# A change to a kernel

A Trainium2 kernel in raw Bass. Each change is traced through the code before it is run; then its result is given, and at the end why.

## The inputs

The reference program's inputs, by name, type and shape:

~~~text
L0_attn_x: float32 [4, 1024, 128]
L0_attn_Wq: float32 [128, 128]
L0_attn_bq: float32 [128]
L0_attn_Wk: float32 [128, 128]
L0_attn_bk: float32 [128]
L0_attn_Wv: float32 [128, 128]
L0_attn_bv: float32 [128]
L0_attn_Wo: float32 [128, 128]
L0_attn_bo: float32 [128]
L0_attn_J_attn: float32 [16, 8, 8]
L0_attn_lambda_attn: float32 []
L0_ffn_centroids: float32 [8, 128]
L0_ffn_gamma: float32 [8, 128]
L0_ffn_beta: float32 [8, 128]
L0_ffn_W1: float32 [8, 512, 128]
L0_ffn_b1: float32 [8, 512]
L0_ffn_W2: float32 [8, 128, 512]
L0_ffn_b2: float32 [8, 128]
L0_c: float32 [4, 128]
L0_wmod: float32 [128, 768]
~~~

## The kernel

This version passes the check below. Parts that the changes do not touch are left out, as marked.

~~~python
import concourse.bass as bass
from concourse import mybir
from contextlib import ExitStack
F32 = mybir.dt.float32
BF16 = mybir.dt.bfloat16
I32 = mybir.dt.int32
ALU = mybir.AluOpType
ACT = mybir.ActivationFunctionType
AX = mybir.AxisListType
B, S, D = 4, 1024, 128
H, HD = 16, 8
E, FF = 8, 512
P = 128
TB = S // P
NT = B * TB
# ... lines 16 to 22 left out
BODY_ROWS = (B - 1) * S
PHASES = ((0, (BODY_ROWS + E * (P - 1)) // P, BODY_ROWS + P, 0),
# ... lines 25 to 33 left out
ROWW = 3 * D + 1
SLOT_ROWS = PHASES[1][3] + E * PHASES[1][2]
U = 8
def build(nc, x, Wq, bq, Wk, bk, Wv, bv, Wo, bo, J, lam, cent, gamma, beta, W1, b1, W2, b2, c, wmod, out):
    ctx = ExitStack()
    with ctx:
        def sb(name, shape, dt=F32):
            return ctx.enter_context(nc.sbuf_tensor(name, shape, dt))
        def sem(name):
            return ctx.enter_context(nc.semaphore(name))
# ... lines 44 to 49 left out
        by_expert = dram("by_expert", [SLOT_ROWS, ROWW])
        w_turned = dram("w_turned", [P, 2 * E * FF])
        X = sb("X", [P, NT, D])
# ... lines 53 to 67 left out
        MB = sb("MB", [P, B, 4, D])
# ... lines 69 to 97 left out
        XS = [half.rearrange("p (r d) -> p r d", r=U)[:, k, :] for half in xs_halves for k in range(U)]
        XSI = [half.bitcast(I32).rearrange("p (r d) -> p r d", r=U)[:, k, :] for half in xs_halves for k in range(U)]
        NX = len(XS)
# ... lines 101 to 104 left out
        YS = Aap[:, 13824:14848].rearrange("p (r d) -> p r d", r=U)
# ... lines 106 to 113 left out
        NUM, DEN, AT, H2f = (T32[:, k, :] for k in range(4))
        H2 = H2f.rearrange("p (t d) -> p t d", d=D)
        PAY = Bap[:, 5120:5120 + TB * ROWW].rearrange("p (t w) -> p t w", w=ROWW)
        PAYI = Bap[:, 5120:5120 + TB * ROWW].bitcast(I32).rearrange("p (t w) -> p t w", w=ROWW)
# ... lines 118 to 120 left out
        after = sb("after", [P, P], BF16)
        iotai = sb("iotai", [P, 96], I32)
        iota_f = sb("iota_f", [P, 96])
        iota_e, iota_t, iota_n = iota_f[:, 0:E], iota_f[:, 0:SLOT_TILES], iota_f[:, 48:48 + NT + 1]
        token = sb("token", [P, NT], I32)
        DENP = sb("DENP", [P, P])
        rt = sb("rt", [P, 4, TB, E])
        rs = sb("rs", [P, 4, TB])
# ... lines 129 to 131 left out
        slot = sb("slot", [P, TB], I32)
        pad_slot = sb("pad_slot", [P, E], I32)
        pad_row = sb("pad_row", [P, ROWW])
# ... lines 135 to 137 left out
        tw = Bap[:, 0:E * (NT + 1)].rearrange("p (e t) -> p e t", e=E)
        tv = Bap[:, 512:512 + SPLIT * (E - 1)].rearrange("p (t e) -> p t e", e=E - 1)
        tu = Bap[:, 800:800 + SPLIT * (E - 1)].rearrange("p (t e) -> p t e", e=E - 1)
        ts = Bap[:, 1100:1100 + 5 * SPLIT].rearrange("p (k t) -> p k t", k=5)
        PS = ctx.enter_context(nc.psum_tensor("PS", [P, 8, HALF], F32))
        ps2 = lambda k: PS[:, k:k + 2, :].rearrange("p a b -> p (a b)")
        (w_in, rows_in, bias_in, j_in, consts_ok, pool_chain, dve_chain, post_chain, cols_ps, cols_ok,
         silu_e, silu_ok, mod_ps, mod_ok, modT_ok, wT_ps, wT_ok, xn_ok, ht_ok, q32_ok, tanh_ok, k32_ok,
         j32_ok, first_ok, split_step, split_ok, split0_q, split0_step, split0_ok, parts0_out, pool_turn,
# ... lines 147 to 159 stand in the diff
        xs_in = [sem(f"xs_in{k}") for k in range(NX)]
        y_out = [sem(f"y_out{k}") for k in range(U)]
        block = ctx.enter_context(nc.Block())
        UNITS = [(qc, kb) for qc in range(2) for kb in range(4 * qc + 4)]
        NU = len(UNITS)
        DIAG = [u for u, (qc, kb) in enumerate(UNITS) if kb >= 4 * qc]
        HALF_END = {max(u for u, (qc, _) in enumerate(UNITS) if qc == q): q for q in range(2)}
# ... lines 167 to 181 left out
        PREP_AT = tuple(9 + 2 * k for k in range(len(PREP)))
# ... lines 183 to 201 left out
        D_COST = dict(denominators=870, attended=1090, stats_x0=800, stats_x1=800, norm_x0=800, norm_x1=800, scale_h=1090,
                      shift_h=1090, stats_h0=800, stats_h1=800, norm_h0=800, norm_h1=800, weigh=80)
# ... lines 204 to 235 left out
        BODIES = dict(first=schedule(True, False, False), middle=schedule(True, True, False), last=schedule(False, True, True))
        N0 = len(FIRST)
        PER = BODIES["middle"][1]
        N1 = N0 + BODIES["first"][1]
        N_END = N1 + (B - 2) * PER + BODIES["last"][1]
        def use(body, b, i):
            return N0 + i if body == "first" else N1 + (b - 1) * PER + i
        def banks(seq):
            at, had, out_ = 0, [None] * 4, []
            for i, (kind, k) in enumerate(seq):
                wide = 2 if kind == "m" and wide_chunk(k) or k == "C" else 1
                at += at % wide
                mine = [(at + w) % 4 for w in range(wide)]
                before = [had[m] for m in mine if had[m] is not None]
# ... lines 250 to 254 left out
        BANKS = {body: banks([(it[2], it[5]) for items in groups for it in items if it[2] != "D"])
                 for body, (groups, _) in BODIES.items()}
        FIRST_BANKS = banks([(kind, k) for kind, _, k in FIRST])
        TAIL_BANKS = ((0, None), (1, None), (0, 0), (1, 1), (0, 2), (0, 4))
        CLAMPED = "the table holds sums of flags and rows that a minimum keeps inside the regions"
        TILES = range(SLOT_TILES)
# ... lines 261 to 274 stand in the diff
        def freed(body, b, i):
            before = BANKS[body][i][1]
            return use(body, b, 0) + MB_ if before is None else use(body, b, before) + 1 + MB_
        def unit_of(body, g, kind, k):
            return next(it[1] for it in BODIES[body][0][g] if it[2] == kind and it[5] == k) // HG + 1
        T_FIRST = FIRST.index(("T", 0, 0))
        assert (NU * HG) % SB_ == 0 and NU % EB == 0
        TENSORS = ((0, q_parts, 0), (2, k_parts, HD), (1, k_parts, 0), (3, q_parts, HD))
        PARTS_OUT = 12 * 16
        @block.sync
        def _(sp):
            sp.dma_start(X[:, 0:TB, :], x[0].rearrange("(t p) d -> p t d", p=P)).then_inc(x_in[0], 16)
# ... lines 287 to 289 left out
            for b in range(1, B):
                sp.dma_start(X[:, b * TB:(b + 1) * TB, :], x[b].rearrange("(t p) d -> p t d", p=P)).then_inc(x_in[b], 16)
            sp.wait_ge(pool_chain, 1)
            for h in range(H):
                sp.dma_start(JB[h * HD:(h + 1) * HD, h * HD:(h + 1) * HD], J[h]).then_inc(j_in, 16)
# ... lines 295 to 313 left out
            def prepared(b):
                sp.wait_ge(stored, b + 1)
                sp.sem_inc(sp_turn, 1)
                sp.wait_ge(va_ok, b + 1)
                sp.sem_inc(sp_turn, 1)
            for n, (k, dst, off) in enumerate(TENSORS):
# ... lines 320 to 323 left out
                for j in range(3):
                    sp.dma_start(dst[0, :, j, off:off + HD, :], T16[:, k, j, :]).then_inc(parts0_out, 16)
# ... lines 326 to 328 left out
            for k in range(2):
                sp.wait_ge(w_ev, 8 * k + 8)
                sp.dma_start(w_turned[:, k * E * FF:(k + 1) * E * FF], WTs[:, k * E * FF:(k + 1) * E * FF]).then_inc(w_out, 16)
            send_maxima(0, T_FIRST)
            sp.wait_ge(w_out, 32)
            for g in range(2, NG):
                load_group(0, g)
            def by_head(b):
                return o_raw[bass.ds(b, 1), :, :, :].rearrange("a g (h r) q -> (a g h) r q", h=HG)
            def load_denominators(b):
                for half in range(2):
                    sp.wait_ge(ot_out[half], ((b + 1) * NG + 1) * 16)
                sp.dma_start(DENP[:, :], by_head(b)[:, HD, :].rearrange("k (t q) -> k t q", t=TB)).then_inc(den_in, 16)
# ... lines 342 to 348 stand in the diff
                    sp.wait_ge(stored, B)
                    sp.wait_ge(sent, b + 1)
# ... lines 351 to 357 stand in the diff
                if body != "first":
                    load_denominators(b - 1)
                for g in range(NG):
                    store_half(b, g, 0)
                    if body == "last" and g == 0:
                        store_reciprocals(b - 1)
                        load_outputs(b - 1)
                    if body != "last" or g + 1 < NG:
                        t_use = next(it[0] for it in BODIES[body][0][g] if it[2] == "T")
# ... lines 367 to 369 left out
                    if g == 1 and body == "middle":
                        load_outputs(b - 1)
                    if body == "last" and g == 2:
                        begin(0)
                    store_half(b, g, 1)
                    if body == "last" and g == 2:
                        sp.wait_ge(pv_ok, (b * NG + g + 1) * NU + EB)
                        for n in range(U):
                            load_tile(n)
                    if g == 0 and body == "middle":
                        store_reciprocals(b - 1)
                    if body != "last" and g:
                        for place in (0, 1) if g == 1 else (g,):
                            sp.wait_ge(pv_ok, (b * NG + place + 1) * NU + EB)
                            load_group(b + 1, place)
# ... lines 385 to 403 stand in the diff
                    _, got = nc.values_load_multi_w_load_instructions(tile_row[0:1, n:gulp_at[n]], engines=[mybir.EngineType.SP], min_val=0,
# ... lines 405 to 410 stand in the diff
            attention(B - 1, "last")
            sp.wait_ge(pv_ok, GROUPS * NU + EB)
# ... lines 413 to 424 stand in the diff
                sp.wait_ge(y_out[n % U], (n - NX) // U * 16 + 16)
                load_tile(n)
        @block.gpsimd
        def _(pool):
            g = nc.gpsimd
            g.memset(ident[:, :], 0.0)
# ... lines 431 to 436 left out
            g.iota(iotai[:, 0:48], [[1, 48]], base=0, channel_multiplier=0)
            g.iota(iotai[:, 48:48 + NT + 1], [[P, NT + 1]], base=0, channel_multiplier=0)
            g.iota(iotai[:, 81:82], [[0, 1]], base=0, channel_multiplier=1)
            g.iota(token[:, :], [[P, NT]], base=0, channel_multiplier=1)
            g.memset(pad_row[:, 0:3 * D], 0.0)
            g.iota(pad_row[:, 3 * D:3 * D + 1].bitcast(I32), [[0, 1]], base=B * S, channel_multiplier=1).then_inc(pool_chain, 1)
# ... lines 443 to 445 left out
            g.affine_select(out=mask[:, S - P:S], in_=mask[:, S - P:S], compare_op=ALU.is_ge, fill=-BIG, base=0,
# ... lines 447 to 453 left out
            g.memset(VA.rearrange("p g t h w -> p (g t h) w")[:, :, HD:VW], 1.0).then_inc(pool_chain, 1)
# ... lines 455 to 457 left out
            def ones(r):
                if r:
                    pool.wait_ge(ones_ok, r)
                g.memset(stacks[KROWS:MROWS, r, 1, :, :], 1.0).then_inc(ones_ok, 1)
            ones(0)
            ones(1)
            pool.wait_ge(ones_ok, 2)
            def split(b, n, done_sem):
                k = TENSORS[n][0]
                pool.wait_ge(first_ok, b * 4 + n + 1)
                a = T32[:, k, :]
                g.tensor_tensor(a, a, T16[:, k, 0, :], ALU.subtract).then_inc(split_step, 1)
                done = 2 * n if isinstance(b, int) and b == 0 else b * 8 - 6 + 2 * n
                pool.wait_ge(split_step, done + 1)
                g.tensor_tensor(T16[:, k, 1, :], a, zero[:, 0:1].to_broadcast([P, S]), ALU.add).then_inc(split_step, 1)
                pool.wait_ge(split_step, done + 2)
                g.tensor_tensor(T16[:, k, 2, :], a, T16[:, k, 1, :], ALU.subtract).then_inc(done_sem, 1)
            split(0, 0, split0_q)
            pool.wait_ge(parts0_out, PARTS_OUT)
            pool.sem_inc(stored, 1)
            def fold_beta():
                pool.wait_ge(beta_in, 16)
                pool.wait_ge(w_ev, 8)
                w1 = W1r.rearrange("p (e c) d -> p e c d", c=FC)
                beta_b = OT[:, :, :].rearrange("p a q -> p (a q)").rearrange("p (e o d) -> p e o d", e=E, o=1).to_broadcast([P, E, FC, D])
                g.tensor_tensor(w1, w1, beta_b, ALU.mult).then_inc(b1_step, 1)
                n, half = 1, D // 2
                while half:
                    pool.wait_ge(b1_step, n)
                    g.tensor_tensor(W1r[:, :, 0:half], W1r[:, :, 0:half], W1r[:, :, half:2 * half], ALU.add).then_inc(b1_step, 1)
                    n, half = n + 1, half // 2
                pool.wait_ge(b1_step, n)
                g.tensor_tensor(b1p[:, :], W1r[:, :, 0], cols[:, 0:E * FC], ALU.add).then_inc(b1_ok, 1)
            fold_beta()
            pool.wait_ge(b1_ok, 1)
            pool.wait_ge(w_out, 32)
            ones(2)
            ones(3)
            pool.wait_ge(ones_ok, NG)
            def residual(b):
                pool.wait_ge(xn_ok, b + 1)
                pool.sem_inc(pool_turn, 1)
                xb = X[:, bass.ds(b * TB, TB), :]
                g.tensor_tensor(xb, xb, ga_bo[:, bass.ds(b, 1), :].to_broadcast([P, TB, D]), ALU.add).then_inc(res_ok, 1)
            def split_batch(b):
                for n, (k, dst, off) in enumerate(TENSORS):
                    split(b, n, split_ok)
                    pool.wait_ge(split_ok, b * 4 + n - 3)
                    pool.sem_inc(pool_turn, 1)
# ... lines 507 to 511 left out
                pool.sem_inc(stored, 1)
            def row_sums(b):
                over = lambda k: MB[:, bass.ds(b, 1), k, :].to_broadcast([P, TB, D])
                pool.wait_ge(h2_ok, b + 1)
                pool.sem_inc(pool_turn, 1)
                g.tensor_tensor(PAY[:, :, D:2 * D], H2, over(3), ALU.mult).then_inc(pool_step, 1)
                pool.wait_ge(pool_step, b * 4 + 1)
                pool.sem_inc(pool_turn, 1)
                g.tensor_tensor(PAY[:, :, D:2 * D], PAY[:, :, D:2 * D], X[:, bass.ds(b * TB, TB), :], ALU.add).then_inc(pool_step, 1)
                g.tensor_tensor(PAYI[:, :, 3 * D], token[:, bass.ds(b * TB, TB)], iotai[:, 0:1].to_broadcast([P, TB]), ALU.add)\
                    .then_inc(pool_step, 1)
            def row_factors(b):
                over = lambda k: MB[:, bass.ds(b, 1), k, :].to_broadcast([P, TB, D])
                pool.wait_ge(alpha_ok, b + 1)
                pool.sem_inc(pool_turn, 1)
                g.tensor_tensor(PAY[:, :, 2 * D:3 * D], rs[:, 2, :].unsqueeze(2).to_broadcast([P, TB, D]), over(3), ALU.mult)\
                    .then_inc(pool_step, 1)
            def scatter_rows(b):
                pool.wait_ge(pool_step, b * 4 + 4)
                pool.sem_inc(pool_turn, 1)
                pool.wait_ge(slots_ok, b + 1)
                pool.sem_inc(pool_turn, 1)
                pool.wait_ge(pay_ok, b + 1)
                pool.sem_inc(pool_turn, 1)
                for t in range(TB):
                    g.indirect_dma_start(by_expert, bass.IndirectOffsetOnAxis(ap=slot[:, t:t + 1], axis=0), PAY[:, t, :], None)\
                        .then_inc(sorted_out, 16)
            def send_rows(b):
                row_sums(b)
                row_factors(b)
                scatter_rows(b)
                pool.wait_ge(sorted_out, (b + 1) * TB * 16)
                pool.sem_inc(sent, 1)
            pool.sem_inc(sent, 1)
            pool.wait_ge(mod_ok, 1)
            residual(0)
            split_batch(1)
            with pool.Fori(2, B) as b:
                split_batch(b)
# ... lines 551 to 566 stand in the diff
        def _(act):
            a = nc.scalar
            row = lambda v: v.rearrange("(a n) -> a n", a=1)
            for r0, src in ((0, b1.rearrange("e (c f) -> (e c) f", f=P)), (32, gamma), (40, beta), (48, cent), (56, c),
                            (60, row(bq)), (61, row(bk))):
                act.dma_start(rows[r0:r0 + src.shape[0], :], src).then_inc(rows_in, 16)
            act.dma_start(bv_b[:, :], row(bv).to_broadcast([P, D])).then_inc(bias_in, 16)
            act.dma_start(bo_b[:, :], row(bo).to_broadcast([P, D])).then_inc(bias_in, 16)
            act.dma_start(lam_c[:, :], row(lam).to_broadcast([P, 1])).then_inc(bias_in, 16)
            act.dma_start(b2_b[:, :], row(b2.rearrange("e d -> (e d)")).to_broadcast([P, E * D])).then_inc(bias_in, 16)
            act.wait_ge(cols_ok, 1)
            a.activation(silu[:, 0, :], cols[:, 56:60], ACT.Exp, scale=-1.0).then_inc(silu_e, 1)
            act.dma_start(W1r, W1.rearrange("e (c f) d -> f (e c) d", f=P)).then_inc(w1_in, 16)
            act.dma_start(OT[:, :, :].rearrange("p a q -> p (a q)"), row(beta.rearrange("e d -> (e d)")).to_broadcast([P, E * D])).then_inc(beta_in, 16)
            act.dma_start(W2r.rearrange("p (e c) f -> p e (c f)", e=E), W2.rearrange("e d n -> d e n")).then_inc(w2_in, 16)
            act.wait_ge(modT_ok, 1)
            act.sem_inc(exp_ok, SB_)
            act.sem_inc(ot_ok, 1)
            for half in range(2):
                act.sem_inc(ot_out[half], 16)
            def tanh_q(b):
                act.wait_ge(q32_ok, b + 1)
                if not (isinstance(b, int) and b == 0):
                    act.wait_ge(stored, b)
                if not isinstance(b, int):
                    act.wait_ge(sent, b - 1)
                a.activation(T32[:, 4, :], T32[:, 0, :], ACT.Tanh, scale=HD ** 0.5).then_inc(tanh_ok, 1)
# ... lines 594 to 605 left out
            def sigmoid(b):
                act.wait_ge(best_ok, b + 1)
                a.activation(rs[:, 1, :], rs[:, 0, :], ACT.Tanh, scale=0.5).then_inc(alpha_t, 1)
# ... lines 609 to 620 left out
            for k in range(16):
                act.wait_ge(w_tr, k + 1)
                src, dst = PS[:, 4 + k % 4, :], WTs[:, k * HALF:(k + 1) * HALF]
                if k < E:
                    a.activation(dst, src, ACT.Identity, scale=cols[:, 32 + k:33 + k]).then_inc(w_ev, 1)
                else:
                    a.activation(dst, src, ACT.Copy).then_inc(w_ev, 1)
            act.wait_ge(b1_ok, 1)
# ... lines 629 to 653 left out
            def begin_tiles():
                act.wait_ge(tiles_ok, 1)
                act.wait_ge(w_back, 32)
# ... lines 657 to 659 left out
            def read_experts(n):
                if n == SPLIT:
                    act.wait_ge(tiles_ok, 2)
                if n in gulp_at:
                    _, got = nc.values_load_multi_w_load_instructions(tile_e[0:1, n:gulp_at[n]], engines=[mybir.EngineType.Activation], min_val=0,
                                                                      max_val=E - 1, skip_runtime_bounds_check_because=CLAMPED)
                    for k, value in enumerate(got):
                        expert[n + k] = value
            def weights(n):
                if n >= 3:
                    act.wait_ge(h_ps, n - 2)
                a.activation(W1C[n % 3], W1T[:, bass.ds(expert[n] * FF, FF)], ACT.Copy).then_inc(w1_ok, 1)
# ... lines 672 to 675 left out
            def hidden(n):
                act.wait_ge(h_ps, n + 1)
                if n >= 3:
                    act.wait_ge(y_ps, n - 2)
# ... lines 680 to 682 left out
                last.then_inc(hr_ok, 1)
# ... lines 684 to 694 left out
        def _(pe):
            t_ = nc.tensor
            mm = t_.matmul
            pe.sem_inc(pv_ok, EB)
# ... lines 699 to 736 left out
            def after_attention(b, step, bank):
# ... lines 738 to 746 left out
                elif step[0] == "H":
                    if half == 0:
                        pe.wait_ge(h2_ok, b + 1)
# ... lines 750 to 765 left out
            def maximum(kind, g, k, free, bank, loads, group):
# ... lines 767 to 783 left out
                for i, h in enumerate(heads):
                    place, at = bank + i // per_bank(t), i % per_bank(t) * n
# ... lines 786 to 794 left out
            def turn_weights(k):
                if k % 8 == 0:
                    pe.wait_ge((w1_in, w2_in)[k // 8], 16)
                if k == 0:
                    pe.wait_ge(mod_ok, 1)
                if k >= 4:
                    pe.wait_ge(w_ev, k - 3)
                for j in range(4):
                    last = t_.transpose(PS[:, 4 + k % 4, j * P:(j + 1) * P], (W1r if k < 8 else W2r)[:, k % 8 * 4 + j, :], ident[:, :])
                last.then_inc(w_tr, 1)
# ... lines 805 to 822 left out
            pe.wait_ge(ones_ok, 2)
            pe.wait_ge(w_ev, 16)
            def attention(b, body):
                trail = []
                for g in range(NG):
                    gi = b * NG + g
                    todo = BODIES[body][0][g]
                    for u, (qc, kb) in enumerate(UNITS):
                        if u == 0:
                            pe.wait_ge(m_in, (gi + 1) * HG * 16)
                            if body == "first" and g == 2:
                                pe.wait_ge(ones_ok, NG)
# ... lines 835 to 860 left out
            pe.wait_ge(w_back, 32)
            pe.wait_ge(tiles_ok, 1)
            expert = {}
            def read_experts(n):
                if n == SPLIT:
                    pe.wait_ge(tiles_ok, 2)
                if n in gulp_at:
                    _, got = nc.values_load_multi_w_load_instructions(tile_e[0:1, n:gulp_at[n]], engines=[mybir.EngineType.PE], min_val=0,
                                                                      max_val=E - 1, skip_runtime_bounds_check_because=CLAMPED)
                    for k, value in enumerate(got):
                        expert[n + k] = value
            def turn(n):
                pe.wait_ge(xs_in[n % NX], (n // NX + 1) * 16)
                if n >= 2:
                    pe.wait_ge(xt_ok, n - 1)
                t_.transpose(PS[:, (2, 5)[n % 2], 0:P], XS[n % NX][:, 0:D], ident[:, :]).then_inc(xsT_ps, 1)
            def up(n):
                pe.wait_ge(xt_ok, n + 1)
                pe.wait_ge(w1_ok, n + 1)
                if n >= 2:
                    pe.wait_ge(hr_ok, n - 1)
# ... lines 882 to 884 left out
                last.then_inc(h_ps, 1)
            def down(n):
                read_experts(n)
                pe.wait_ge(hr_ok, n + 1)
                if n >= 2:
                    pe.wait_ge(ys_step, 2 * n - 3)
# ... lines 891 to 893 left out
                last.then_inc(y_ps, 1)
# ... lines 895 to 912 left out
        def _(dve):
# ... lines 914 to 919 left out
            def tt(o, a, b_, op):
                return v.tensor_tensor(o, a, b_, op)
# ... lines 922 to 945 left out
            dve.sem_inc(max_used, MB_)
# ... lines 947 to 957 left out
            v.tensor_copy(silu_b[:, :, :], silu[:, 3, :].unsqueeze(2).to_broadcast([P, B, P])).then_inc(silu_ok, 1)
# ... lines 959 to 976 left out
            v.tensor_scalar(modT[:, 1, :], PS[:, 2, B:2 * B], 1.0, None, ALU.add).then_inc(modT_ok, 1)
            dve.wait_ge(modT_ok, 1)
            def conditioning():
# ... lines 980 to 988 left out
                tt(ga_bo[:, :, :], MB[:, :, 0, :], bo_b[:, :].unsqueeze(1).to_broadcast([P, B, D]), ALU.mult).then_inc(mod_ok, 1)
                dve.wait_ge(mod_ok, 1)
            def norm_row(b, t):
                if t == 0 and (not isinstance(b, int) or b):
                    dve.wait_ge(stored, b)
                if t == 0 and not isinstance(b, int):
                    dve.wait_ge(sent, b - 1)
# ... lines 996 to 998 left out
            def projected(b, step, bank):
# ... lines 1000 to 1002 left out
                later = not isinstance(b, int) or b > 0
                if what == "X":
                    v.tensor_scalar(HT[:, part], src, modT[:, 1, bass.ds(b, 1)], modT[:, 0, bass.ds(b, 1)], ALU.mult, ALU.add)\
                        .then_inc(max_used, 1)
                elif what == "Q":
                    v.tensor_scalar(T32[:, 0, part], src, HD ** -0.5, bqs[:, :], ALU.mult, ALU.add).then_inc(max_used, 1)
                elif what == "K":
                    v.tensor_scalar(T32[:, 1, part], src, cols[:, 61:62], None, ALU.add).then_inc(max_used, 1)
                elif what == "J":
                    v.tensor_copy(T32[:, 3, part], src).then_inc(max_used, 1)
                else:
# ... lines 1014 to 1016 left out
                    for g in range(NG):
                        last = tt(VA[:, g, half * 4:half * 4 + 4, :, 0:HD],
                                  src[:, 0:HALF].rearrange("p (t g h w) -> p g t h w", t=4, g=NG, h=HG)[:, g],
                                  bv_b[:, g * HG * HD:(g + 1) * HG * HD].rearrange("p (h w) -> p h w", h=HG).unsqueeze(1)
                                  .to_broadcast([P, 4, HG, HD]), ALU.add)
# ... lines 1022 to 1031 stand in the diff
            AT_NORM_X = AT_ROOT_X + MOMENTS
            AT_SCALE, AT_STATS_H, AT_ROOT_H = AT_NORM_X + 1, AT_NORM_X + 2, AT_NORM_X + 3
            AT_NORM_H = LINKS = AT_ROOT_H + MOMENTS
            RANK, PLACE, ROUTE_LINKS = 4, 5, 7
            def half_stats(src, half):
                for t in range(half * 4, half * 4 + 4):
# ... lines 1038 to 1040 left out
            def half_norm(b, dst, src, half):
                for t in range(half * 4, half * 4 + 4):
                    last = v.tensor_scalar(dst(t), src(t), ln2[:, 0, t:t + 1], ln2[:, 7, t:t + 1], ALU.subtract, ALU.mult)
                return last
            x_tile = lambda b: lambda t: X[:, bass.ds(b * TB + t, 1), :].rearrange("p a d -> p (a d)")
            h_tile = lambda t: H2[:, t, :]
            row_tile = lambda t: PAY[:, t, 0:D]
            def only_dve(b, step):
                if step == "denominators":
                    dve.wait_ge(den_in, (b + 1) * 16)
                    dve.sem_inc(dve_turn, 1)
                    v.reciprocal(DENP[:, :], DENP[:, :]).then_inc(den_ok, 1)
                elif step == "attended":
                    dve.wait_ge(num_in, (b + 1) * 2 * 16)
                    tt(AT[:, :], NUM[:, :], DEN[:, :], ALU.mult).then_inc(at_ok, 1)
# ... lines 1056 to 1062 left out
                elif step == "scale_h":
                    linked(b, AT_SCALE)
                    tt(H2, H2, over(b, 2), ALU.mult).then_inc(post_chain, 1)
                elif step == "shift_h":
                    linked(b, AT_SCALE + 1)
                    tt(H2, H2, over(b, 1), ALU.add).then_inc(h2_ok, 1)
                elif step in ("stats_h0", "stats_h1"):
                    dve.wait_ge(h2_ok, b + 1)
                    dve.sem_inc(dve_turn, 1)
                    half_stats(h_tile, int(step[-1]))
                elif step in ("norm_h0", "norm_h1"):
                    linked(b, AT_NORM_H)
                    last = half_norm(b, row_tile, h_tile, int(step[-1]))
                    if step[-1] == "1":
                        last.then_inc(pay_ok, 1)
                elif step[0] in ("root_x", "root_h"):
                    n = (AT_ROOT_X if step[0] == "root_x" else AT_ROOT_H) + step[1]
                    linked(b, n)
                    moment_step(step[1], L2, stat2).then_inc(post_chain, 1)
                elif step[0] == "best":
                    best(b, step[1])
                elif step[0] == "place":
                    place_rows(b, step[1])
                elif step == "pads":
# ... lines 1087 to 1093 stand in the diff
                    v.tensor_scalar(rs[:, 2, :], rs[:, 1, :], 0.5, 0.5, ALU.mult, ALU.add).then_inc(alpha_ok, 1)
            flat = lambda r: r.rearrange("p t d -> p (t d)")
            sc, cand, onehot, rank = (rt[:, k, :, :] for k in range(4))
            col = lambda r: r.unsqueeze(2).to_broadcast([P, TB, E])
            def best(b, n):
                if n == 0:
                    v.tensor_reduce(rs[:, 0, :], sc, AX.X, ALU.max).then_inc(best_ok, 1)
                    return
                if n == 1:
                    dve.wait_ge(best_ok, b + 1)
                    dve.sem_inc(dve_turn, 1)
                    last = tt(cand, sc, col(rs[:, 0, :]), ALU.is_ge)
                else:
                    after_routing(b, n - 1)
                if n == 2:
                    last = v.scalar_tensor_tensor(cand, cand, -float(E), iota_e.unsqueeze(1).to_broadcast([P, TB, E]), ALU.mult, ALU.add)
                elif n == 3:
                    last = v.tensor_reduce(rs[:, 3, :], cand, AX.X, ALU.min)
                elif n == 4:
                    last = tt(onehot, cand, col(rs[:, 3, :]), ALU.is_equal)
                if n == 5:
                    v.tensor_copy(ohb[:, :], flat(onehot)).then_inc(oh_ok, 1)
                else:
                    last.then_inc(route_chain, 1)
            def place_rows(b, n):
                if n == 0:
                    after_routing(b, RANK + 1)
                    tt(rank, rank, onehot, ALU.mult).then_inc(route_chain, 1)
                    return
                after_routing(b, PLACE + n)
                if n == 1:
                    v.tensor_reduce(rs[:, 3, :], rank, AX.X, ALU.add).then_inc(route_chain, 1)
                else:
                    v.tensor_copy(slot[:, :], rs[:, 3, :]).then_inc(slots_ok, 1)
            def tile_table(phase):
                first, tiles, region_rows, offset = PHASES[phase]
                tw_, tv_, tu_ = tw, tv[:, 0:tiles, :], tu[:, 0:tiles, :]
                iota_ = iota_t[:, 0:tiles]
                many, total, region, step_row = (ts[:, k, 0:E] for k in range(4))
                rows_, ones_ = ts[:, 3, 0:tiles], ts[:, 4, 0:tiles]
                link(v.scalar_tensor_tensor(many, iota_e, -float(region_rows), base[:, :], ALU.mult, ALU.add))
                if offset:
# ... lines 1136 to 1151 stand in the diff
                link(v.tensor_scalar(rows_, rows_, region[:, 0:1], None, ALU.add))
                link(v.tensor_scalar(rows_, rows_, base[:, E - 1:E], None, ALU.min))
                v.tensor_copy(tile_row[:, first:first + tiles], rows_).then_inc(tiles_ok, 1)
# ... lines 1155 to 1160 stand in the diff
                    if half == 0:
                        dve.wait_ge(res_ok, b + 1)
                        dve.sem_inc(dve_turn, 1)
                    rows_ = flat(X[:, bass.ds(b * TB + half * 4, 4), :])
                    tt(rows_, rows_, PS[:, bank, :], ALU.add).then_inc(max_used, 1)
                elif step[0] == "H":
                    v.tensor_copy(AT[:, half * HALF:(half + 1) * HALF], PS[:, bank, :]).then_inc(max_used, 1)
                elif step == "S":
                    v.tensor_copy(flat(sc), PS[:, bank, 0:TB * E]).then_inc(max_used, 1)
                else:
                    tt(rank, PS[:, bank, 0:TB * E].rearrange("p (t e) -> p t e", e=E),
                       base[:, :].unsqueeze(1).to_broadcast([P, TB, E]), ALU.add)
                    tt(few[:, :], PS[:, bank + 1, 0:E], base[:, :], ALU.add).then_inc(route_chain, 1)
                    after_routing(b, RANK + 1)
                    v.tensor_copy(base[:, :], few[:, :]).then_inc(max_used, 1)
            def maximum(kind, place, k, index, bank, group):
# ... lines 1177 to 1180 left out
                if kind == "R":
                    reduced(group, k, bank)
                    dve.wait_ge(max_used, index + 1 + MB_)
                    dve.sem_inc(h2t_ok if k == "H1" else dve_turn, 1)
                    return
                if kind == "P":
                    projected(group, PREP[k], bank)
                    signal = dict(X1=ht_ok, Q1=q32_ok, K1=k32_ok, J1=j32_ok, V1=va_ok).get(PREP[k])
                    if signal is not None:
                        dve.wait_ge(max_used, index + 1 + MB_)
                        dve.sem_inc(signal, 1)
# ... lines 1192 to 1200 left out
                if t >= 4:
                    h = heads[0]
                    dve.sem_inc(dve_turn, 1)
                    src = src.rearrange("p a q -> p (a q)")[:, 0:n]
                    v.tensor_tensor_reduce(out=src, in0=src, in1=mask[:, S - n:S], scale=1.0, scalar=-3e38, op0=ALU.add, op1=ALU.max,
                                           accum_out=maxima[:, place, h * TB + t:h * TB + t + 1]).then_inc(max_used, 1)
                else:
# ... lines 1208 to 1211 left out
                    v.tensor_reduce(block_max[:, place % 2, heads[0]:heads[-1] + 1, t, 0:t + 1],
                                    src.rearrange("p h (c q) -> p h c q", q=P), AX.X, ALU.max).then_inc(max_used, 1)
                if k == NM - 1:
                    dve.wait_ge(max_used, index + 1 + MB_)
                    v.tensor_reduce(maxima[:, place, :].rearrange("p (h t) -> p h t", h=HG)[:, :, 0:4], block_max[:, place % 2, :, :, :], AX.X, ALU.max)\
                        .then_inc(row_max, 1)
                    dve.wait_ge(row_max, group + 1)
# ... lines 1219 to 1226 left out
                    tt(mparts[:, :, 2, :], rest, mparts[:, :, 1, :], ALU.subtract).then_inc(m_parts_ok, 1)
            for t in range(TB):
                norm_row(0, t)
            def split0(n):
# ... lines 1231 to 1234 left out
                tt(a, a, T16[:, k, 0, :], ALU.subtract).then_inc(split0_step, 1)
# ... lines 1236 to 1238 left out
                tt(T16[:, k, 2, :], a, T16[:, k, 1, :], ALU.subtract).then_inc(split0_ok, 1)
# ... lines 1240 to 1246 left out
            def attention(b, body):
                for g in range(NG):
                    for n, (i, _, kind, place, ahead, k) in enumerate(BODIES[body][0][g]):
                        maximum(kind, place, k, use(body, b, i), BANKS[body][i][0] if kind != "D" else None,
# ... lines 1251 to 1254 left out
            attention(0, "first")
# ... lines 1256 to 1259 left out
            def read_experts(n):
                if n == SPLIT:
                    dve.wait_ge(tiles_ok, 2)
                if n in gulp_at:
                    _, got = nc.values_load_multi_w_load_instructions(tile_e[0:1, n:gulp_at[n]], engines=[mybir.EngineType.DVE], min_val=0,
                                                                      max_val=E - 1, skip_runtime_bounds_check_because=CLAMPED)
                    for k, value in enumerate(got):
                        expert[n + k] = value
            def finished(n):
                read_experts(n)
                dve.wait_ge(y_ps, n + 1)
                if n >= U:
                    dve.wait_ge(y_out[n % U], n // U * 16)
                y = YS[:, n % U, :]
# ... lines 1274 to 1286 stand in the diff
                if n + TURNS < SLOT_TILES:
                    turned(n + TURNS)
                finished(n)
                for step in TAIL_AT.get(n, ()):
                    if step in POST:
                        k = POST.index(step)
# ... lines 1293 to 1298 left out
_OUTS = [((B, S, D), 'float32')]
# ... lines 1300 to 1319 left out
~~~

## The check

Each version is built for the chip and then run in the instruction-level simulator with its race detector on. The run must end, and the outputs must be finite and agree with the reference within bounds. A version can fail by a data race, a semaphore race, a deadlock, NaN or inf, wrong values, a read of memory that it has not written, or a refusal by the build. The simulator fills memory that was never written with NaN and refuses most reads of bytes that still belong to an earlier tile.

## Change 1, to the kernel above

~~~diff
--- before.py
+++ after.py
@@ -147,13 +147,13 @@
          parts_out, stored, va_ok, max_ps, max_used, dve_turn, m_split, m_parts_ok, m_in, s_ps, exp_ok,
          pv_ok, ot_ok, res_ok, bn_ok, den_in, den_ok, rden_out, num_in, at_ok, h2_ok, h2t_ok, best_ok,
          alpha_t, alpha_ok, pay_ok, oh_ok, slots_ok, pool_step, sorted_out, sent, pads_ok, w1_in, w2_in, w_tr, w_ev, w_out, beta_in, b1_step, b1_ok, w_back,
-         tiles_ok, xsT_ps, xt_ok, w1_ok, h_ps, hr_ok, y_ps, ys_step, ys_ok, sp_turn, pads_out, ones_ok, route_chain, row_max, bias_ok) = [sem(n) for n in (
+         tiles_ok, xsT_ps, xt_ok, w1_ok, h_ps, hr_ok, y_ps, ys_step, ys_ok, sp_turn, pads_out, ones_ok, route_chain, row_max, bias_ok, last_sums, last_adds) = [sem(n) for n in (
             "w_in rows_in bias_in j_in consts_ok pool_chain dve_chain post_chain cols_ps cols_ok silu_e silu_ok "
             "mod_ps mod_ok modT_ok wT_ps wT_ok xn_ok ht_ok q32_ok tanh_ok k32_ok j32_ok first_ok split_step "
             "split_ok split0_q split0_step split0_ok parts0_out pool_turn parts_out stored va_ok max_ps "
             "max_used dve_turn m_split m_parts_ok m_in s_ps exp_ok pv_ok ot_ok res_ok bn_ok den_in den_ok "
             "rden_out num_in at_ok h2_ok h2t_ok best_ok alpha_t alpha_ok pay_ok oh_ok slots_ok pool_step sorted_out sent "
-            "pads_ok w1_in w2_in w_tr w_ev w_out beta_in b1_step b1_ok w_back tiles_ok xsT_ps xt_ok w1_ok h_ps hr_ok y_ps ys_step ys_ok sp_turn pads_out ones_ok route_chain row_max bias_ok").split()]
+            "pads_ok w1_in w2_in w_tr w_ev w_out beta_in b1_step b1_ok w_back tiles_ok xsT_ps xt_ok w1_ok h_ps hr_ok y_ps ys_step ys_ok sp_turn pads_out ones_ok route_chain row_max bias_ok last_sums last_adds").split()]
         stack_in = [sem(f"stack_in{g}") for g in range(NG)]
         x_in = [sem(f"x_in{b}") for b in range(B)]
         ot_out = [sem(f"ot_out{k}") for k in range(2)]
@@ -261,14 +261,16 @@
         GULPS = [(n, min(n + U, end)) for first, end in ((0, SPLIT), (SPLIT, SLOT_TILES)) for n in range(first, end, U)]
         gulp_at = {n: m for n, m in GULPS}
         TURNS, UPS = 3, 2
-        R_AT = {9: ("O0", "O1"), 16: ("H0", "H1"), 18: ("S",), 20: ("C",)}
-        ACT_AT = {19: "sigmoid"}
+        R_AT = {6: ("O0", "O1"), 15: ("H0", "H1"), 17: ("S",), 19: ("C",)}
+        ACT_AT = {18: "sigmoid"}
+        POOL_AT = {15: 0, 16: 1, 17: 2, 18: 3, 19: 4, 20: 5, 22: 6}
         spread = lambda name, n0, at, per, n1=MOMENTS: tuple((at + (n - n0) // per, (name, n)) for n in range(n0, n1))
-        TAIL = ((2, "denominators"), (8, "attended"), (9, "O0"), (9, "stats_x0"), (9, "O1"), (10, "stats_x1")) + \
-            spread("root_x", 0, 10, 5) + ((13, "norm_x0"), (13, "norm_x1"), (14, "scale_h"), (15, "shift_h"), (16, "H0"), (16, "H1"), (16, "stats_h0"), (17, "stats_h1")) + \
-            spread("root_h", 0, 17, 5, 5) + ((18, "S"), (18, ("best", 0))) + spread("best", 1, 19, 5, 6) + \
-            ((20, "weigh"), (20, "C")) + tuple((21, ("place", n)) for n in range(3)) + ((21, "pads"),) + spread("root_h", 5, 21, 5) + \
-            ((22, "norm_h0"), (22, "norm_h1"), (23, "table"))
+        TAIL = ((0, "denominators"), (5, "attended"), (6, "O0"), (6, "stats_x0"), (7, "O1"), (7, "stats_x1")) + \
+            spread("root_x", 0, 8, 5) + ((11, "norm_x0"), (12, "norm_x1"), (13, "scale_h"), (14, "shift_h"), (15, "H0"), (15, "stats_h0"), (16, "H1"), (16, "stats_h1"),
+             (17, ("root_h", 0)), (17, "S"), (17, ("best", 0)), (17, ("root_h", 1)), (17, ("best", 1)), (17, ("root_h", 2))) + \
+            tuple((18, (name, k)) for n in range(2, 6) for name, k in (("best", n), ("root_h", n + 1))) + \
+            ((19, "weigh"), (19, "C")) + tuple((19 + (n == 2), it) for n in range(3) for it in (("root_h", 7 + n), ("place", n))) + ((20, "pads"),) + \
+            spread("root_h", 10, 20, 3) + ((22, "norm_h0"), (23, "norm_h1")) + tuple((24 + n, "table") for n in range(5))
         TAIL_AT = {}
         for n_, step_ in TAIL:
             TAIL_AT.setdefault(n_, []).append(step_)
@@ -342,7 +344,7 @@
             def store_reciprocals(b):
                 sp.wait_ge(den_ok, b + 1)
                 sp.dma_start(r_den[bass.ds(b, 1), :, :].rearrange("a h (t q) -> (a h t) q", t=TB), DENP[:, :]).then_inc(rden_out, 16)
-            def load_outputs(b):
+            def load_outputs(b, last=False):
                 sp.wait_ge(rden_out, (b + 1) * 16)
                 sp.sem_inc(sp_turn, 1)
                 if isinstance(b, int):
@@ -351,7 +353,8 @@
                 else:
                     sp.wait_ge(stored, b + 3)
                     sp.sem_inc(sp_turn, 1)
-                sp.dma_start(NUM[:, :], by_head(b)[:, 0:HD, :]).then_inc(num_in, 16)
+                if not last:
+                    sp.dma_start(NUM[:, :], by_head(b)[:, 0:HD, :]).then_inc(num_in, 16)
                 sp.dma_start(DEN[:, :], r_den[bass.ds(b, 1), :, :].rearrange("a h (o q) -> (a h) o q", o=1).to_broadcast([H, HD, S]))\
                     .then_inc(num_in, 16)
             def attention(b, body):
@@ -385,19 +388,6 @@
                     if body == "last" and g < 2:
                         sp.wait_ge(pv_ok, (b * NG + g + 1) * NU + EB)
                         sp.dma_start((W1T, W2T)[g], w_turned[:, g * E * FF:(g + 1) * E * FF]).then_inc(w_back, 16)
-            def begin(phase):
-                first, tiles, region, offset = PHASES[phase]
-                sp.wait_ge(pads_ok, phase + 1)
-                for e in range(E):
-                    pad = sp.value_load(pad_slot[0:1, e:e + 1], min_val=0, max_val=SLOT_ROWS - P)
-                    sp.dma_start(by_expert[bass.ds(pad, P), :], pad_row[:, :]).then_inc(pads_out, 16)
-                sp.wait_ge(pads_out, (phase + 1) * E * 16)
-                sp.wait_ge(sorted_out, (NT - TB, NT)[phase] * 16)
-                sp.wait_ge(tiles_ok, phase + 1)
-            def load_tile(n):
-                if n == 0 or n >= U:
-                    read_rows(n)
-                sp.dma_start(XS[n % NX], by_expert[bass.ds(tile_rows[n], P), :]).then_inc(xs_in[n % NX], 16)
             tile_rows = {}
             def read_rows(n):
                 if n in gulp_at:
@@ -405,6 +395,20 @@
                                                                       max_val=SLOT_ROWS - P, skip_runtime_bounds_check_because=CLAMPED)
                     for k, value in enumerate(got):
                         tile_rows[n + k] = value
+            def begin(phase):
+                first, tiles, region, offset = PHASES[phase]
+                sp.wait_ge(pads_ok, phase + 1)
+                for e in range(E):
+                    pad = sp.value_load(pad_slot[0:1, e:e + 1], min_val=0, max_val=SLOT_ROWS - P)
+                    sp.dma_start(by_expert[bass.ds(pad, P), :], pad_row[:, :]).then_inc(pads_out, 16)
+                sp.wait_ge(tiles_ok, phase + 1)
+                read_rows(first)
+                sp.wait_ge(pads_out, (phase + 1) * E * 16)
+                sp.wait_ge(sorted_out, (NT - TB, NT)[phase] * 16)
+            def load_tile(n):
+                if n not in tile_rows:
+                    read_rows(n)
+                sp.dma_start(XS[n % NX], by_expert[bass.ds(tile_rows[n], P), :]).then_inc(xs_in[n % NX], 16)
             attention(0, "first")
             with sp.Fori(1, B - 1) as b:
                 attention(b, "middle")
@@ -413,12 +417,15 @@
             for n in (8, 9, 10):
                 load_tile(n)
             load_denominators(B - 1)
+            sp.wait_ge(stored, B)
+            sp.wait_ge(sent, B)
+            sp.dma_start(NUM[:, :], by_head(B - 1)[:, 0:HD, :]).then_inc(num_in, 16)
             for n in (11, 12, 13):
                 load_tile(n)
             store_reciprocals(B - 1)
             for n in (14, 15):
                 load_tile(n)
-            load_outputs(B - 1)
+            load_outputs(B - 1, last=True)
             for n in range(NX, SLOT_TILES):
                 if n == SPLIT:
                     begin(1)
@@ -551,16 +558,43 @@
                 send_rows(b - 2)
             send_rows(B - 2)
             out_rows = out.rearrange("b s d -> (b s) d")
+            b = B - 1
+            def last_rows(piece):
+                if piece is None:
+                    return
+                gain = MB[:, b, 3, :]
+                if piece == 0:
+                    pool.wait_ge(h2_ok, B)
+                if piece in (0, 1):
+                    for t in range(piece * 4, piece * 4 + 4):
+                        g.tensor_tensor(PAY[:, t, D:2 * D], H2[:, t, :], gain, ALU.mult).then_inc(last_sums, 1)
+                if piece in (2, 3):
+                    if piece == 2:
+                        pool.wait_ge(last_sums, TB)
+                    for t in range(piece * 4 - 8, piece * 4 - 4):
+                        g.tensor_tensor(PAY[:, t, D:2 * D], PAY[:, t, D:2 * D], X[:, b * TB + t, :], ALU.add).then_inc(last_adds, 1)
+                    if piece == 3:
+                        g.tensor_tensor(PAYI[:, :, 3 * D], token[:, b * TB:(b + 1) * TB], iotai[:, 0:1].to_broadcast([P, TB]), ALU.add)\
+                            .then_inc(last_adds, 1)
+                if piece in (4, 5):
+                    if piece == 4:
+                        pool.wait_ge(alpha_ok, B)
+                    for t in range(piece * 4 - 16, piece * 4 - 12):
+                        g.tensor_tensor(PAY[:, t, 2 * D:3 * D], rs[:, 2, t:t + 1].to_broadcast([P, D]), gain, ALU.mult).then_inc(last_adds, 1)
+                if piece == 6:
+                    pool.wait_ge(last_adds, 2 * TB + 1)
+                    pool.wait_ge(slots_ok, B)
+                    pool.wait_ge(pay_ok, B)
+                    for t in range(TB):
+                        g.indirect_dma_start(by_expert, bass.IndirectOffsetOnAxis(ap=slot[:, t:t + 1], axis=0), PAY[:, t, :], None)\
+                            .then_inc(sorted_out, 16)
             for n in TILES:
+                pool.wait_ge(ys_step, n * 2 + 2)
+                g.tensor_tensor(YS[:, n % U, :], YS[:, n % U, :], XS[n % NX][:, D:2 * D], ALU.add).then_inc(ys_ok, 1)
                 pool.wait_ge(ys_ok, n + 1)
                 g.indirect_dma_start(out_rows, bass.IndirectOffsetOnAxis(ap=XSI[n % NX][:, 3 * D:3 * D + 1], axis=0), YS[:, n % U, :],
                                      None, bounds_check=B * S - 1, oob_is_err=False).then_inc(y_out[n % U], 16)
-                if n == 16:
-                    row_sums(B - 1)
-                if n == 20:
-                    row_factors(B - 1)
-                if n == 22:
-                    scatter_rows(B - 1)
+                last_rows(POOL_AT.get(n))
             for k in range(U):
                 pool.wait_ge(y_out[k], (SLOT_TILES - k + U - 1) // U * 16)
         @block.scalar
@@ -1022,10 +1056,12 @@
                     last.then_inc(max_used, 1)
             def linked(b, n):
                 dve.wait_ge(post_chain, b * LINKS + n)
-                dve.sem_inc(dve_turn, 1)
+                if not isinstance(b, int):
+                    dve.sem_inc(dve_turn, 1)
             def after_routing(b, n):
                 dve.wait_ge(route_chain, b * ROUTE_LINKS + n)
-                dve.sem_inc(dve_turn, 1)
+                if not isinstance(b, int):
+                    dve.sem_inc(dve_turn, 1)
             L2 = lambda k: ln2[:, k, :]
             over = lambda b, k: MB[:, bass.ds(b, 1), k, :].to_broadcast([P, TB, D])
             AT_X1, AT_ROOT_X = 0, 1
@@ -1087,7 +1123,11 @@
                     dve.wait_ge(slots_ok, b + 1)
                     v.tensor_copy(pad_slot[:, :], base[:, :]).then_inc(pads_ok, 1)
                 elif step == "table":
-                    tile_table(b + 2 - B)
+                    if b == B - 2:
+                        for _ in tile_table(0):
+                            pass
+                    else:
+                        next(last_table)
                 else:
                     assert step == "weigh"
                     dve.wait_ge(alpha_t, b + 1)
@@ -1136,16 +1176,20 @@
                     link(v.tensor_scalar(many, many, float(offset), None, ALU.subtract))
                 link(tt(tw_, many.unsqueeze(2).to_broadcast([P, E, NT + 1]), iota_n.unsqueeze(1).to_broadcast([P, E, NT + 1]), ALU.is_gt))
                 link(v.tensor_reduce(many, tw_, AX.X, ALU.add))
+                yield
                 link(v.memset(ts[:, 4, :], 1.0))
                 link(v.tensor_tensor_scan(total, ts[:, 4, 0:E], many, 0.0, ALU.mult, ALU.add))
                 link(tt(region, total, many, ALU.subtract))
+                yield
                 link(v.tensor_scalar(region, region, -float(P), float(offset), ALU.mult, ALU.add))
                 link(v.scalar_tensor_tensor(region, iota_e, float(region_rows), region, ALU.mult, ALU.add))
                 link(tt(step_row[:, 0:E - 1], region[:, 1:E], region[:, 0:E - 1], ALU.subtract))
+                yield
                 link(tt(tv_, total[:, 0:E - 1].unsqueeze(1).to_broadcast([P, tiles, E - 1]),
                         iota_.unsqueeze(2).to_broadcast([P, tiles, E - 1]), ALU.is_le))
                 link(tt(tu_, tv_, step_row[:, 0:E - 1].unsqueeze(1).to_broadcast([P, tiles, E - 1]), ALU.mult))
                 link(v.tensor_reduce(ones_, tv_, AX.X, ALU.add))
+                yield
                 v.tensor_copy(tile_e[:, first:first + tiles], ones_)
                 link(v.tensor_reduce(rows_, tu_, AX.X, ALU.add))
                 link(v.scalar_tensor_tensor(rows_, iota_, float(P), rows_, ALU.mult, ALU.add))
@@ -1155,6 +1199,7 @@
                 dve.wait_ge(tiles_ok, phase + 1)
                 if phase == 0:
                     link(v.tensor_scalar(base[:, :], iota_e, float(PHASES[1][2]), float(PHASES[1][3]), ALU.mult, ALU.add))
+                yield
             def reduced(b, step, bank):
                 half = int(step[1]) if len(step) > 1 else 0
                 if step[0] == "O":
@@ -1274,13 +1319,12 @@
                 tt(y, PS[:, 6 + n % 2, 0:D], b2_b[:, bass.ds(expert[n] * D, D)], ALU.add).then_inc(ys_step, 1)
                 dve.wait_ge(ys_step, n * 2 + 1)
                 tt(y, y, XS[n % NX][:, 2 * D:3 * D], ALU.mult).then_inc(ys_step, 1)
-                dve.wait_ge(ys_step, n * 2 + 2)
-                tt(y, y, XS[n % NX][:, D:2 * D], ALU.add).then_inc(ys_ok, 1)
             def turned(n):
                 dve.wait_ge(xsT_ps, n + 1)
                 if n >= 3:
                     dve.wait_ge(h_ps, n - 2)
                 v.tensor_copy(XT[:, n % 3, :], PS[:, (2, 5)[n % 2], 0:P]).then_inc(xt_ok, 1)
+            last_table = tile_table(1)
             for n in range(TURNS):
                 turned(n)
             for n in TILES:
~~~

### Trace

1. The diff, hunk by hunk:
 - Two semaphores are added, `last_sums` and `last_adds`.
 - `R_AT`, `ACT_AT` and `TAIL` are retimed, `POOL_AT` is new, and `"table"` becomes five entries at tiles 24 to 28.
 - `load_outputs` gains `last`, which skips the `NUM` load.
 - `begin`, `load_tile` and `read_rows` on the sync queue are reordered.
 - The `NUM` load of the last batch moves up, behind `stored` and `sent`.
 - The final `YS` add moves from Vector to Pool, and Pool gains `last_rows`.
 - `linked` and `after_routing` drop a `dve_turn` increment when `b` is an int.
 - `tile_table` becomes a generator with five yields, and phase 1 is stepped by `next(last_table)`.

2. New semaphores: both names stand in the unpacking tuple and in the name string, last in each, so the counts grow alike. The Trainium skill gives 256 semaphores per core. Part of the total is left out, but the growth is two.

3. The moved add. For tile 0 Vector raises `ys_step` to 1 and then 2, and Pool waits `n * 2 + 2` = 2. For tile 15 Pool waits 32, and for the last tile n it again waits 2n+2. Both Vector writes of that `YS` slot are then complete. Pool's add raises `ys_ok`, and `pool.wait_ge(ys_ok, n + 1)` holds the indirect store until the add has completed. All operands are SBUF, which Pool may touch. Does Vector rewrite the slot too early? `dve.wait_ge(y_out[n % U], n // U * 16)` covers it: tile 8 waits for 16 on slot 0, which comes after Pool's add of tile 0.

4. The early `NUM` load. `sent` gets one increment up front, then one per `send_rows` for batches 0, 1 and 2, so it reaches 4 = B. Batch B-2's `attended` multiply has by then consumed the previous `NUM` contents. `num_in` still gets two increments of 16 for the last batch, one from the early load and one from `load_outputs(B - 1, last=True)`, so `(b + 1) * 2 * 16` is still the right target.

5. The first tail steps. `"denominators"` runs at tile 0 on Vector and waits `den_in`. Sync issues tiles 8, 9, 10 and then `load_denominators`; the printed lines put no Vector progress of that tail in its way. `store_reciprocals` then waits `den_ok`, and `load_outputs` follows. `"attended"` at 5 needs both loads, which sync issues before its loop over tiles 16 onward. Tiles 0 to 15 are loaded or issued by then, so there is no cycle here.

6. `last_rows` ordering. Piece 0 follows tile 15 and waits `h2_ok`, raised by `shift_h` at Vector tile 14. Piece 2 waits `last_sums` = 8, which is eight multiplies, and piece 3 follows it on Pool. Piece 4 at 19 waits `alpha_ok`, raised by `weigh` at Vector 19, after the sigmoid at ACT 18 and `best` 0 at Vector 17. `last_adds` gets 4 + 4 + 1 + 4 + 4 = 17 = `2 * TB + 1`. Piece 6 at 22 waits `pay_ok`, raised at Vector 23. Does Vector 23 need a later Pool store? Its `y_out[7]` target is 32, which is tile 15's store, already issued. That wait is satisfiable.

7. Route and moment counts. `best` 1 to 4 gives `route_chain` 4 links, `C` the fifth, `place` 0 and 1 the sixth and seventh. The interleaving keeps `root_h` in ascending order: 0, 1, 2, then 3 to 6, then 7 to 9, then 10 up. The increments dropped in `linked` and `after_routing` are of `dve_turn`; the data waits on `post_chain` and `route_chain` remain.

8. The generator. `next(last_table)` is called five times. Call 1 runs to the yield after the reduction of `many`, call 2 to the yield after `region`, call 3 to the one after `step_row`, call 4 to the one after `ones_`. Call 5 runs `v.tensor_copy(tile_row[...], rows_).then_inc(tiles_ok, 1)` and ends at the last yield. With `(24 + n, "table") for n in range(5)`, the second increment of `tiles_ok` is issued at Vector's iteration n = 28. Phase 0 is drained by the `for _ in tile_table(0)` loop, giving `tiles_ok` = 1.

9. Who needs `tiles_ok` = 2, and for which tile? Phase 0 has `(BODY_ROWS + E * (P - 1)) // P` = (3072 + 1016) // 128 = 4088 // 128 = 31 tiles, indices 0 to 30. The first phase 1 tile is therefore 31. The definition of `SPLIT` is left out, but `GULPS` splits the tiles there, and `begin(1)` and the `read_experts` waits for the second table use it, which fits 31. Sync at n = 31 calls `begin(1)`, which does `sp.wait_ge(tiles_ok, phase + 1)`, that is 2, before `load_tile(31)`.

10. Does Vector reach the fifth table call without tile 31? Its loop is `if n + TURNS < SLOT_TILES: turned(n + TURNS)`, then `finished(n)`, then the `TAIL_AT` steps. `TURNS` is 3.
 - n = 24: `turned(27)`, `finished(24)`, table call 1.
 - n = 27: `turned(30)`, then call 4. Tile 30 is the last of phase 0 and needs no `begin(1)`.
 - n = 28: `turned(31)` comes first. It executes `dve.wait_ge(xsT_ps, 32)`.

11. What raises `xsT_ps` to 32? Only PE's `turn(31)`, which first does `pe.wait_ge(xs_in[15], (31 // 16 + 1) * 16)` = 32. The first 16 come from tile 15; the second 16 come from `load_tile(31)`. Sync issues that load after `begin(1)`, which waits for `tiles_ok` = 2, and that increment lies behind `turned(31)` on Vector's own stream. The cycle is Vector → PE → sync → Vector.

12. Could another line break it? `xs_in[15]` is raised in `load_tile` alone, for n % 16 = 15. Vector runs its stream in order, so the table call cannot pass the blocked wait. Before the change the whole table ran at 23, after `turned(26)`, leaving several tiles of slack. The new placement is one tile past the limit: the latest safe iteration is 27. The new order inside `begin` (`tiles_ok` before `pads_out`) does not alter this.

13. Forecast: the semaphore counts and the new Pool accesses close on the printed lines. The stop at Vector n = 28 occurs on every schedule, since it depends on stream order and counts alone. No earlier fault was found, so the run should hang with Vector waiting for `xsT_ps` = 32, PE for tile 31's load, and sync for `tiles_ok` = 2. The remaining doubt is the unseen definition of `SPLIT`.

Verdict before the run: it deadlocks (chance of passing: 4 in 100).

### Result

The version deadlocked.

~~~text
DeadlockException: Deadlock detected!
simulate(): machine quiescent with 6 timeline(s) still parked — deadlock:
  Core 0: SP waits for DVE, DVE waits for PE, PE waits for SP.
  The program has branches, so an instruction said to be still to come may never run.
  Core 0: SP is stuck at I-1031 (TensorLoad, kernel.py:394): tiles_ok (Sem172) is 1 and must be >= 2. DVE I-15304 (TensorCopy, kernel.py:1198) would add 1, but comes 11 instructions after I-15282, where DVE is stuck.
  Core 0: DVE is stuck at I-15282 (EventSemaphore, just before kernel.py:1326): xsT_ps (Sem173) is 31 and must be >= 32. PE I-11653 (Matmult, kernel.py:910) would add 1, but comes 1 instruction after I-11652, where PE is stuck; 14 more instructions would add to it.
  Core 0: PE is stuck at I-11652 (EventSemaphore, just before kernel.py:910): xs_in15 (Sem214) is 16 and must be >= 32. SP I-1047 (DMACopy, kernel.py:411) would add 16, but comes 3 instructions after I-1031, where SP is stuck.
  Core 0: PL is stuck at I-1741 (TensorTensor, kernel.py:593): ys_step (Sem179) is 56 and must be >= 58. DVE I-15286 (TensorTensor, kernel.py:955) would add 1, but comes 4 instructions after I-15282, where DVE is stuck; 35 more instructions would add to it.
  Core 0: ACT is stuck at I-5038 (TensorLoad, kernel.py:698): tiles_ok (Sem172) is 1 and must be >= 2. DVE I-15304 (TensorCopy, kernel.py:1198) would add 1, but comes 11 instructions after I-15282, where DVE is stuck.
~~~

## Trying a fix

Steps 10 and 11 found this: DVE's stuck wait is `turned(31)` (`xsT_ps` 31 of 32), PE's is `xs_in15` (16 of 32), SP's is `tiles_ok` (1 of 2). The fifth table piece must run by tile 27, so all five start at 23, still after `norm_h1`.

~~~diff
--- before.py
+++ after.py
@@ -271,5 +271,5 @@
             tuple((18, (name, k)) for n in range(2, 6) for name, k in (("best", n), ("root_h", n + 1))) + \
             ((19, "weigh"), (19, "C")) + tuple((19 + (n == 2), it) for n in range(3) for it in (("root_h", 7 + n), ("place", n))) + ((20, "pads"),) + \
-            spread("root_h", 10, 20, 3) + ((22, "norm_h0"), (23, "norm_h1")) + tuple((24 + n, "table") for n in range(5))
+            spread("root_h", 10, 20, 3) + ((22, "norm_h0"), (23, "norm_h1")) + tuple((23 + n, "table") for n in range(5))
         TAIL_AT = {}
         for n_, step_ in TAIL:
~~~

The fifth piece now follows `finished(27)` and precedes `turned(31)`. The failed run had `ys_step` at 56, so tile 27 had got that far without the second table. `base` is settled at 19, and the first piece comes after `norm_h1`, where the passing kernel built the whole table. The main risk is a race or wrong value in the retimed tail that the deadlock hid, since Pool's new sums and the dropped increments are not yet proved. Chance of passing: 80 in 100.

The patched version passed the check.

The pass confirms that the ring is gone when the last piece runs at 27; the patched version was not run on a chip. The patch cures the fault: the signal now precedes the wait that needs it. It keeps one piece per tile and gives up only the later start, with no iteration to spare. Issuing the fifth call ahead of `turned(31)` in iteration 28 would also put the signal before the wait, but this was not run. No hunk was tested alone.

## Why change 1 failed

The rule that decides the case is in the code: a wait cannot be met if it depends, even through other engines, on an increment that lies behind it in its own stream. Before the change a single `"table"` step built the whole second table at tile 23, well ahead of the look-ahead that needs it.

A chip would hang as well, since the Trainium skill (Debugging Trainium Hangs) lists unsatisfiable semaphore waits as a cause; this was not run on one.

The trace in hindsight. The forecast was right, and by the real cause: steps 8, 10 and 11 decide the case and hold.

Step 12's "the latest safe iteration is 27" is borne out on one side by the patched version, which makes the fifth call there and passes, and on the other by the failing run with the call at 28. Step 9 took `SPLIT` as 31 although its definition is left out; the stop at tile 31 supports that.

The trace named no second fault, and none showed. The other changes, among them the moved `YS` add and the early `NUM` load, pass together in the patched version under the check.

To carry over. When work that signals another engine is moved to, or split over, later iterations of a software-pipelined loop, find the iteration of its last increment. Then check whether a look-ahead step earlier in that same stream already waits on something which needs that increment.
